# A change to a kernel

A Trainium2 kernel in raw Bass. Each change is traced through the code before it is run; then its result is given, and at the end why.

## The inputs

From the reference program:

~~~python
kernel_name = 'mk_vit_tower_d1_tok_img768_r4_52bf28'
~~~

The reference program's inputs, by name, type and shape:

~~~text
x: float32 [64, 12, 224, 224]
L0_tok_channel_weights: float32 [12, 192]
L0_attn_W_qkv: float32 [192, 576]
L0_attn_W_proj: float32 [192, 192]
L0_attn_b_proj: float32 [192]
L0_attn_proj_mat: float32 [44, 16]
L0_ffn_Wg: float32 [192, 8]
L0_ffn_W1: float32 [8, 192, 384]
L0_ffn_b1: float32 [8, 384]
L0_ffn_W2: float32 [8, 384, 192]
L0_ffn_b2: float32 [8, 192]
~~~

## The kernel

This version passes the check below. Parts that the changes do not touch are left out, as marked.

~~~python
from contextlib import ExitStack
import concourse.bass as bass
from concourse import mybir
ALU = mybir.AluOpType
ACT = mybir.ActivationFunctionType
AX = mybir.AxisListType
F32 = mybir.dt.float32
BF16 = mybir.dt.bfloat16
I32 = mybir.dt.int32
U32 = mybir.dt.uint32
F32R = mybir.dt.float32r
B, C, IMG, PATCH = 64, 12, 224, 16
NP = IMG // PATCH
TOK = NP * NP
HT = TOK // 2
NT = 2 * B
T = B * TOK
D = 192
NH, HD, M = 12, 16, 44
HM = NH * M
HALF = HM // 2
PAIRS = NH // 2
PM = 2 * M
UC = C + 1
UW = 32
WIN = 8 * UC
STEP = WIN + 2 * UC
EPS_F = 1e-4
EPS_LN = 1e-5
K6 = 6 * C
NPART = 6 * HD
NE, HID = 8, 384
GC = D + NE
ROW = D + 2
ST = 512
SQ = ST // 128
ETILES = (2 * T + NE * (ST - 1)) // ST
REG = T + ST
SPARE = 8
XROWS = NE * REG + SPARE * ST
YROWS = 2 * T + (NE + SPARE) * ST
ROWS = B * C * NP
STRIP = PATCH * IMG
XT = ROWS // 128
XS = 4
CDQ, CDK = 2 * D, 2 * D + HM
WC = 2 * D + 2 * HM
VH = 6 * C
PL = 96
KCH = 112
Q = 4
QT = NT // Q
QK = T // KCH // Q
ROUNDS = XT // XS
WORK = 10350
RING = 5
XSL = 4
PSL = 4
YSL = 4
GG = 4
def vit_block(nc, x, cw, w_qkv, w_proj, b_proj, proj, wg, w1, b1, w2, b2, out):
    with ExitStack() as ctx:
        def sb(name, shape, dt=F32):
            return ctx.enter_context(nc.sbuf_tensor(name, shape, dt))
        def sem(name):
            return ctx.enter_context(nc.semaphore(name))
        def sems(name, n):
            return [sem(f"{name}{i}") for i in range(n)]
        pooled_d = nc.dram_tensor("pooled_d", [B, C, TOK], F32).ap()
        slots_d = nc.dram_tensor("slots_d", [XROWS, ROW], F32).ap()
        y_d = nc.dram_tensor("y_d", [YROWS, D], F32).ap()
        h2 = sb("h2", [128, NT * GC])
        xt = h2[:, 0:XS * STRIP].rearrange("p (s n) -> p s n", s=XS)
        h2v = h2[0:HT, :].rearrange("p (t n) -> p t n", t=NT)
        us32 = sb("us32", [128, T // 2])
        us = us32[:, :].bitcast(BF16)
        work = sb("work", [128, WORK])
        def carve(at, rows, shape, dt=F32, of=work):
            size = 1
            for n in shape:
                size *= n
            words = (size + 1) // 2 if dt == BF16 else size
            part = of[0:rows, at:at + words]
            if dt != F32:
                part = part.bitcast(dt)
            names = [f"n{i}" for i in range(len(shape))]
            if len(shape) > 1:
                part = part.rearrange(f"p ({' '.join(names)}) -> p {' '.join(names)}",
                                      **dict(zip(names[1:], shape[1:])))
            return part, at + words
        ident = sb("ident", [128, 128])
        identb = sb("identb", [128, 128], BF16)
        negib = sb("negib", [128, 128], BF16)
# ... lines 94 to 103 left out
        uu, end = carve(0, HT, [NT, K6], BF16)
        pcr, end = carve(end, C, [T // Q])
        var1, end = carve(end, HT, [6, NT])
        pt, end = carve(XS * STRIP, HT, [NT, C], of=h2)
        gp, end = carve(end, HT, [NT, C], of=h2)
        wall, end = carve(end, C, [WC], of=h2)
        wparts, end = carve(end, C, [3, WC], BF16, of=h2)
        wqkv_s, end = carve(end, NPART, [2, 3 * D], of=h2)
        bd, end = carve(end, NPART, [HALF], of=h2)
        wpt, end = carve(end, NPART, [2, D], of=h2)
        bv, end = carve(end, NPART, [2, 6, C], of=h2)
        cw13t, end = carve(end, NPART, [2, C + 1], of=h2)
        cwct, end = carve(end, NPART, [2, C], of=h2)
        w12t, end = carve(end, NPART, [6, C], of=h2)
        wg_s, end = carve(end, NPART, [2, NE], of=h2)
        proj_s, end = carve(end, M, [6, HD], of=h2)
        strips, end = carve(end, 128, [RING, XS, NP], of=h2)
        wgc, end = carve(end, NPART, [2, NE], of=h2)
        cwm, end = carve(end, C, [2], of=h2)
        cw13, end = carve(end, C + 1, [D], of=h2)
        cwc, end = carve(end, C, [D], of=h2)
        wproj_s, end = carve(end, NPART, [2, GC], of=h2)
        km, end = carve(end, KCH, [T // KCH], of=h2)
        cwg, end = carve(end, C + 1, [GC], of=h2)
        assert end <= NT * GC
        kmx = sb("kmx", [128, 3])
        ek, end = carve(0, HT, [2, 2, HM])
# ... lines 131 to 133 left out
        dk, end = carve(end, HT, [2, 2, NH])
        kut, end = carve(end, 2 * UW, [HALF])
        sq, end = carve(end, HT, [2, 2 * D])
# ... lines 137 to 141 left out
        eqt, end = carve(end, 128, [2, PAIRS, TOK])
        rd = sb("rd", [HT, 2, NH])
        at, end = carve(end, HT, [2, 2, NH * C])
        ats = sb("ats", [128, 2, 2, TOK])
        bn = sb("bn", [HT, NT, 6])
        gs, end = carve(end, HT, [QT, NE])
        oh, end = carve(end, HT, [2, QT, NE])
        tmp, end = carve(end, HT, [QT, NE])
        ohb, end = carve(end, HT, [NE, QT], BF16)
        run, end = carve(end, HT, [NE, QT])
        rank, end = carve(end, HT, [NE, QT])
        st, end = carve(end, HT, [10, QT])
        dp, end = carve(end, HT, [QT, 2, 2])
        idx, end = carve(end, HT, [QT, 2])
        hb, end = carve(end, HT, [XSL, 2, ROW])
        hbi, end = carve(end, HT, [XSL, 2], U32)
        dsti, end = carve(end, 128, [NT, 2], I32)
        padi, end = carve(end, 128, [NE + SPARE, SQ], I32)
        tab, end = carve(end, 128, [2 * NE + ETILES], I32)
        tabf, end = carve(end, 128, [2 * NE + ETILES])
        seen, end = carve(end, HT, [NE])
        assert end <= WORK
        pad, end = carve(0, 128, [PSL, SQ, ROW], of=us32)
        cx, end = carve(end, 128, [8, NE], of=us32)
        tl, end = carve(end, 128, [2, ETILES, NE], of=us32)
        tj, end = carve(end, 128, [2, ETILES], of=us32)
        assert end <= T // 2
        where = sb("where", [1, 2 * ETILES + NE], I32)
        xtr = sb("xtr", [NPART, 2, 2, ST], F32R)
        w1r = sb("w1r", [NPART, 2, 2 * HID], F32R)
        w1t, end = carve(0, NPART, [2, 2 * HID], of=us32)
        w2t, end = carve(end, 128, [2, 3, D], of=us32)
        assert end <= T // 2
        xin, end = carve(0, 128, [2, SQ, ROW])
        b1t, end = carve(end, 128, [2, 3])
        b2t, end = carve(end, 128, [2, D])
        hid, end = carve(end, 128, [3, ST])
        ys, end = carve(end, 128, [2, SQ, D])
        ypr, end = carve(end, 128, [2, SQ, 2])
        ydst, end = carve(end, 128, [2, SQ], U32)
        assert end <= WORK
        yin, end = carve(0, HT, [YSL, GG, 2, D])
        assert end <= WORK
        p_kd = ctx.enter_context(nc.psum_tensor("p_kd", [128, 2, 512], F32))
        p_qd = ctx.enter_context(nc.psum_tensor("p_qd", [128, 2, 512], F32))
        p_qk = ctx.enter_context(nc.psum_tensor("p_qk", [128, 512], F32))
        p_m = ctx.enter_context(nc.psum_tensor("p_m", [128, 512], F32))
        p_qt = ctx.enter_context(nc.psum_tensor("p_qt", [128, 2, 512], F32))
        x_in = sems("x_in", XS)
        pooled = sems("pooled", XS)
        strip_out = [sems(f"strip_out{r}_", XS) for r in range(RING)]
        w_in = sem("w_in")
# ... lines 194 to 257 left out
        w1_ld = sems("w1_ld", 2)
        w1_hi = sem("w1_hi")
        w1_lo = sem("w1_lo")
        w2_ld = sems("w2_ld", 2)
        xt_ps = sem("xt_ps")
        xt_hi = sem("xt_hi")
        xt_done = sem("xt_done")
        hid_ps = sem("hid_ps")
# ... lines 266 to 276 left out
        GSTEPS = 46
        def gate(dve, q):
            o = GSTEPS * q
            def steps(n):
                dve.wait_ge(gate_d, o + n)
            def tt(out, a, b, op):
                dve.tensor_tensor(out, a, b, op).then_inc(gate_d, 1)
            def bc(a):
                return a.unsqueeze(2).to_broadcast([HT, QT, NE])
# ... lines 286 to 363 left out
        def token_rows(dve, n, m, s):
            dve.tensor_copy(hbi[:, s, :], idx[:, bass.ds(m, 1), :].rearrange("p a k -> p (a k)")).then_inc(hb_done, 1)
            for k in range(2):
                dve.tensor_scalar(hb[:, s, k, 0:D], h2v[:, bass.ds(n, 1), 0:D].rearrange("p a n -> p (a n)"),
                                  st[:, 8, bass.ds(m, 1)], st[:, 9, bass.ds(m, 1)], ALU.subtract, ALU.mult)\
                   .then_inc(hb_done, 1)
                dve.tensor_copy(hb[:, s, k, D:ROW], dp[:, bass.ds(m, 1), k, :].rearrange("p a n -> p (a n)"))\
                   .then_inc(hb_done, 1)
        def scatter(pool, n, s):
            pool.wait_ge(hb_done, 5 * n + 5)
            pool.sem_inc(sent, 1)
            for k in range(2):
                pool.indirect_dma_start(out=slots_d[:, :],
                                        out_offset=bass.IndirectOffsetOnAxis(ap=hbi[:, s, k:k + 1], axis=0),
                                        in_=hb[:, s, k, :], in_offset=None).then_inc(hb_out[s], 16)
        def gate_roots(act, q):
            act.wait_ge(gate_d, GSTEPS * q + 7)
            act.activation(st[:, 6, :], st[:, 5, :], ACT.Sqrt).then_inc(gate_a, 1)
            act.wait_ge(gate_d, GSTEPS * q + 26)
            act.activation(st[:, 4, :], st[:, 3, :], ACT.Exp).then_inc(gate_a, 1)
        def gate_counts(pe, q):
            pe.wait_ge(gate_d, GSTEPS * q + 25)
            chosen = ohb[:, :, :].rearrange("p e t -> p (e t)")
            pe.matmul(p_m[0:HT, 0:NE * QT], trib[0:HT, 0:HT], chosen, start=True, stop=True)
            pe.matmul(p_m[0:HT, NE * QT:2 * NE * QT], onesb[0:HT, 0:HT], chosen, start=True, stop=True)\
              .then_inc(gate_p, 1)
            pe.wait_ge(gate_d, GSTEPS * q + 39)
        LAG = B // Q + 2
# ... lines 392 to 394 left out
        with nc.Block() as block:
            @block.sync
            def _(sp):
                def load(t, s):
                    sp.dma_start(xt[:, s, :], x_v[bass.ds(t, 1)].rearrange("a p n -> (a p) n"))\
                      .then_inc(x_in[s], 16)
                def freed(s):
                    return pooled[s]
# ... lines 403 to 414 left out
                def load_rows(b, s):
                    sp.dma_start(ats[PL:PL + C, s, 1, :], pooled_d[bass.ds(b, 1)].rearrange("a c t -> (a c) t"))\
                      .then_inc(pl_in[s], 16)
# ... lines 418 to 425 left out
            def _(pool):
# ... lines 427 to 442 left out
                for par in range(2):
                    part = umask[:, :, par, :]
                    pool.affine_select(out=part, in_=part, compare_op=ALU.is_gt, fill=0.0,
                                       base=M if par == 0 else 1 - M, pattern=[[0, 3], [0, UC]],
                                       channel_multiplier=-1 if par == 0 else 1).then_inc(cst, 1)
                pool.affine_select(out=vmask[:, :], in_=vmask[:, :], compare_op=ALU.is_ge, fill=0.0,
                                   base=0, pattern=[[-HD, 6]], channel_multiplier=1).then_inc(cst, 1)
# ... lines 450 to 511 left out
                def key_features(b, s, t):
                    pool.wait_ge(dk_done, 2 * b + t + 1)
                    e = ek[:, s, t, :].rearrange("p (h m) -> p h m", m=M)
                    pool.tensor_tensor(e, e, dk[:, s, t, :].unsqueeze(2).to_broadcast([HT, NH, M]), ALU.mult)\
                        .then_inc(k1_done, 1)
                for t in range(2):
                    key_features(0, 0, t)
                def image(b, s, more=True, rows=True):
                    for t in range(2):
                        if more:
                            key_features(b + 1, 1 - s, t)
                        if rows:
                            scatter(pool, 2 * (b - LAG) + t, 2 * s + t)
# ... lines 525 to 535 left out
            def _(act):
                def store(q, r, s):
                    i = RING * q + r
                    act.wait_ge(pooled[s], i + 1)
                    act.dma_start(pooled_v[bass.ds(XS * i + s, 1)].rearrange("a p j -> (a p) j"),
                                  strips[:, r % RING, s, :]).then_inc(strip_out[r % RING][s], 16)
                def stores(q, r, first=False):
                    i = RING * q + r
                    store(q, r, 0)
# ... lines 545 to 562 left out
                act.wait_ge(setup_p, 1)
                act.copy(cwct[:, :, :], p_m[0:NPART, 0:2 * C].rearrange("p (c n) -> p c n", c=2)).then_inc(setup_a, 1)
                act.copy(cw13t[:, :, :], p_m[0:NPART, 32:32 + 2 * (C + 1)].rearrange("p (c n) -> p c n", c=2))\
                   .then_inc(setup_a, 1)
                act.copy(wpt[:, :, :], p_m[0:NPART, 64:64 + 2 * D].rearrange("p (c n) -> p c n", c=2)).then_inc(setup_a, 1)
                stores(0, 2)
                act.wait_ge(setup_p, 2)
                act.copy(wall[:, 0:2 * D], p_kd[0:C, 0, 0:2 * D]).then_inc(setup_a, 1)
                act.copy(w12t[:, :, :], p_qd[0:NPART, 0, 0:6 * C].rearrange("p (c n) -> p c n", c=6)).then_inc(setup_a, 1)
                act.mul(gram[:, :], p_qd[0:C, 1, 0:C], 1.0 / D).then_inc(setup_a, 1)
                act.copy(cwg[:, D:GC], p_qk[0:C + 1, 0:NE]).then_inc(setup_a, 1)
                for g in range(2):
                    act.copy(wproj_s[:, g, D:GC], p_qk[0:NPART, 16 + 16 * g:16 + 16 * g + NE]).then_inc(setup_a, 1)
                act.wait_ge(w_in, 96)
                act.copy(cwg[:, 0:D], cw13[:, :]).then_inc(setup_a, 1)
                act.wait_ge(setup_a, 10)
                act.wait_ge(blank, 9)
# ... lines 580 to 586 left out
                for g in range(2):
                    act.copy(wvp[0:VH, g, :], p_m[0:VH, GC * g:GC * g + GC]).then_inc(setup_a, 1)
                stores(0, 4)
                act.wait_ge(setup_d, 7)
                for r, part in enumerate((0, 1, 2, 0, 1, 0)):
                    act.dma_start(w72[C * r:C * r + C, :], wparts[:, part, :]).then_inc(w72_in, 16)
                def token_rows(q):
                    act.wait_ge(pt_ps, q + 1)
                    act.copy(pt[:, bass.ds(QT * q, QT), :], p_m[0:HT, 0:QT * C].rearrange("p (t c) -> p t c", t=QT))\
                       .then_inc(pt_cp, 1)
                    act.copy(gp[:, bass.ds(QT * q, QT), :], p_qk[0:HT, 0:QT * C].rearrange("p (t c) -> p t c", t=QT))\
                       .then_inc(pt_cp, 1)
                def split(q):
# ... lines 600 to 602 left out
                    act.wait_ge(ln1, 13 * q + 10)
                    act.copy(uu[:, t, C:2 * C], uu[:, t, 0:C]).then_inc(ln1a, 1)
                    act.copy(uu[:, t, 2 * C:3 * C], uu[:, t, 0:C]).then_inc(ln1a, 1)
                    act.wait_ge(ln1, 13 * q + 12)
                    act.copy(uu[:, t, 4 * C:5 * C], uu[:, t, 3 * C:4 * C]).then_inc(ln1a, 1)
                    for g in range(QT // GG):
                        n = QT // GG * q + g
# ... lines 610 to 624 left out
                act.wait_ge(stab, 1)
                def front(b, s, t, first=False, turn=None):
                    n = 2 * b + t
                    act.wait_ge(qk_ready, n + 1)
                    if not (first):
                        act.wait_ge(ss_done, n - 1)
                    act.activation(sq[:, t, :], p_qk[0:HT, 0:2 * D], ACT.Square).then_inc(sq_done, 1)
                    act.wait_ge(kd_ready, n + 1)
                    act.activation(ek[:, s, t, :].rearrange("p (g n) -> p g n", g=2), p_kd[0:HT, :, 0:HALF],
# ... lines 634 to 639 left out
                def tokens(b, s):
                    act.copy(u1s[:, s, :, :, 0:C], ut[:, bass.ds(2 * b, 2), :].unsqueeze(2)
                             .to_broadcast([HT, 2, 2, C])).then_inc(u1_done, 1)
                def query_exp(b, s, r):
                    act.wait_ge(qt_ps, 3 * b + r + 1)
                    act.activation(eqt[0:PM, s, 2 * r:2 * r + 2, :],
                                   p_qt[0:PM, r % 2, 0:2 * TOK].rearrange("p (a t) -> p a t", a=2),
                                   ACT.Exp).then_inc(eq_done, 1)
                def query_eps(b, s, r):
                    act.wait_ge(eq_done, 3 * b + r + 1)
                    act.activation(eqt[0:PM, s, 2 * r:2 * r + 2, :], eqt[0:PM, s, 2 * r:2 * r + 2, :], ACT.Identity,
                                   bias=epsc[0:PM, 0:1]).then_inc(eqe_done, 1)
                def turned(b, s):
                    if not (isinstance(b, int) and b < 2):
                        act.wait_ge(g_ps, b - 1)
                    act.copy(ats[0:VH, s, :, :], p_kd[0:VH, :, HALF:HALF + TOK]).then_inc(ats_done, 1)
                def rows(b):
                    act.wait_ge(g_ps, b + 1)
                    act.copy(h2v[:, bass.ds(2 * b, 2), :], p_m[0:HT, 0:2 * GC].rearrange("p (t n) -> p t n", t=2))\
                       .then_inc(h2_done, 1)
# ... lines 660 to 662 left out
                front(0, 0, 1, first=True)
                def image(b, s, first=False, more=True):
                    if more:
                        if not (isinstance(b, int) and b == 0):
# ... lines 667 to 703 left out
            def _(dve):
                def reduced(q, r, s):
                    i = RING * q + r
                    dve.wait_ge(x_in[s], 16 * i + 16)
                    if r >= RING:
                        dve.wait_ge(strip_out[r % RING][s], 16 * (q + r // RING))
                    dve.tensor_reduce(strips[:, r % RING, s, :],
                                      xt[:, s, :].rearrange("p (k j l) -> p j k l", k=PATCH, l=PATCH),
                                      AX.XY, ALU.add).then_inc(pooled[s], 1)
                def pool_tiles(q, r, first=False, then=None):
                    for s in range(XS - 1):
                        reduced(q, r, s)
                        if then is not None:
                            then(s)
                    if then is not None:
                        then(XS - 1)
# ... lines 720 to 725 left out
                dve.wait_ge(setup_d, 2)
                dve.tensor_scalar(cwc[:, :], cw13[0:C, :], cwm[:, 1:2], None, ALU.subtract).then_inc(setup_d, 1)
                pool_tiles(0, 2)
                dve.wait_ge(setup_p, 1)
# ... lines 730 to 744 left out
                dve.wait_ge(setup_d, 4)
                dve.tensor_tensor(wall[:, :], wall[:, :], wparts[:, 0, :], ALU.subtract).then_inc(setup_d, 1)
                dve.wait_ge(setup_d, 5)
                dve.tensor_copy(wparts[:, 1, :], wall[:, :]).then_inc(setup_d, 1)
                dve.wait_ge(setup_d, 6)
                dve.tensor_tensor(wparts[:, 2, :], wall[:, :], wparts[:, 1, :], ALU.subtract).then_inc(setup_d, 1)
                def normalise(q):
                    o = 13 * q
# ... lines 753 to 774 left out
                    dve.wait_ge(ln1, o + 10)
                    dve.tensor_tensor(gp[:, t, :], ut[:, t, :], uu[:, t, 0:C], ALU.subtract).then_inc(ln1, 1)
                    dve.wait_ge(ln1, o + 11)
                    dve.tensor_copy(uu[:, t, 3 * C:4 * C], gp[:, t, :]).then_inc(ln1, 1)
# ... lines 779 to 781 left out
                def key_max(q, first=0, last=QK):
                    for n in range(first, last):
                        src = (p_kd, p_qd)[n % 2]
                        dve.wait_ge(km_ps, QK * q + n + 1)
                        dve.tensor_reduce(km[:, bass.ds(QK * q + n, 1)], src[0:KCH, :, 0:HALF], AX.XY, ALU.max)\
                           .then_inc(km_cp, 1)
# ... lines 788 to 793 left out
                        def some(s):
                            k = XS * r + s
                            key_max(q, QK * k // (3 * XS), QK * (k + 1) // (3 * XS))
# ... lines 797 to 804 left out
                def squares(b, s, t):
                    dve.wait_ge(sq_done, 2 * b + t + 1)
                    dve.tensor_reduce(ss[:, s, t, :], sq[:, t, :].rearrange("p (h d) -> p h d", d=HD), AX.X, ALU.add)\
                       .then_inc(ss_done, 1)
                def query_max(b, s, t):
                    dve.wait_ge(qd_ready, 2 * b + t + 1)
                    dve.tensor_reduce(qm[:, s, t, :].rearrange("p (g h) -> p g h", g=2),
                                      p_qd[0:HT, :, 0:HALF].rearrange("p g (h m) -> p g h m", m=M),
                                      AX.X, ALU.max).then_inc(qm_done, 1)
                def shift(b, s):
# ... lines 815 to 822 left out
                    dve.wait_ge(sh_step, 6 * b + 2)
                    dve.tensor_tensor(shf[:, 1], shf[:, 0], s3[:, :, 0:NH], ALU.subtract).then_inc(sh_step, 1)
                    dve.wait_ge(sh_step, 6 * b + 3)
                    dve.tensor_copy(s3[:, :, NH:2 * NH], shf[:, 1]).then_inc(sh_step, 1)
                    dve.wait_ge(sh_step, 6 * b + 4)
                    dve.tensor_tensor(shf[:, 2], shf[:, 1], s3[:, :, NH:2 * NH], ALU.subtract).then_inc(sh_step, 1)
                    dve.wait_ge(sh_step, 6 * b + 5)
                    dve.tensor_copy(s3[:, :, 2 * NH:3 * NH], shf[:, 2]).then_inc(sh_step, 1)
                def spread(b, s):
                    if not (isinstance(b, int) and b < 2):
                        dve.wait_ge(att_ps, b - 1)
                    dve.wait_ge(ku_ps, b + 1)
                    for g in range(2):
                        at0 = g * (3 * WIN + 2 * UC)
                        src = p_m[0:PM, 0:3 * 2 * UW].rearrange("p (a g c) -> p a g c", a=3, g=2)[:, :, g, 0:UC]
                        dve.tensor_tensor(
                            kuw[0:PM, s, at0:at0 + 3 * STEP].rearrange("p (a w) -> p a w", a=3)[:, :, 0:2 * UC]
                            .rearrange("p a (e c) -> p a e c", e=2),
                            src.unsqueeze(2).to_broadcast([PM, 3, 2, UC]), umask[:, :, :, :], ALU.mult)\
                           .then_inc(kuw_done, 1)
                def statistics(b):
                    dve.wait_ge(h2_done, b + 1)
                    for t in range(2):
                        dve.bn_stats(bn[:, bass.ds(2 * b + t, 1), :].rearrange("p a n -> p (a n)"),
                                     h2v[:, bass.ds(2 * b + t, 1), 0:D].rearrange("p a n -> p (a n)"))\
                           .then_inc(bn_done, 1)
                def shifted(b):
                    dve.wait_ge(sh_ps, b + 1)
                    dve.tensor_copy(sht[0:3 * NH, :], p_qd[0:3 * NH, 0, HALF:HALF + TOK]).then_inc(sht_done, 1)
                for t in range(2):
                    squares(0, 0, t)
# ... lines 854 to 856 left out
                def send(b, s, t, part):
                    if part is not None:
                        n = 2 * (b - LAG) + t
                        if not (isinstance(b, int) and b < LAG + 2):
                            dve.wait_ge(hb_out[2 * s + t], 16 * (b - s - LAG))
                        token_rows(dve, n, n - QT * part, 2 * s + t)
                def image(b, s, first=False, more=True, part=None):
                    if more:
                        squares(b + 1, 1 - s, 0)
# ... lines 866 to 911 left out
            def _(pe):
# ... lines 913 to 991 left out
                def front(b, t, turned=None):
# ... lines 993 to 995 left out
                    if not fresh:
                        pe.wait_ge(sq_done, n)
                    pe.matmul(p_qk[0:HT, 0:2 * D], u, w72[:, 0:2 * D], start=True, stop=True).then_inc(qk_ready, 1)
                    if not fresh:
                        pe.wait_ge(ek_done, n)
# ... lines 1001 to 1016 left out
                def turn_rows(b, s):
                    pe.wait_ge(at_done, 2 * b + 2)
                    for t in range(2):
                        for g in range(2):
                            mm = pe.transpose(p_kd[0:VH, g, HALF + HT * t:HALF + HT * t + HT],
                                              at[:, s, t, VH * g:VH * g + VH], ident[0:HT, 0:HT])
                    return mm
                def queries(b, s, r):
                    u = us[:, bass.ds(TOK * b, TOK)]
                    for a in range(2):
                        p = 2 * r + a
                        pe.matmul(p_qt[0:PM, r % 2, TOK * a:TOK * a + TOK], w72[:, CDQ + PM * p:CDQ + PM * p + PM], u,
                                  start=True, stop=False)
                        mm = pe.matmul(p_qt[0:PM, r % 2, TOK * a:TOK * a + TOK], ind3[:, PM * p:PM * p + PM], sht[:, :],
                                       start=False, stop=True)
                    mm.then_inc(qt_ps, 1)
                def channel_keys(b, s):
                    pe.wait_ge(k1_done, 2 * b + 2)
                    pe.wait_ge(u1_done, b + 1)
                    for g in range(2):
                        for t in range(2):
                            pe.matmul(p_m[UW * g:UW * g + UW, 0:HALF], u1s[:, s, t, g, :],
                                      ek[:, s, t, HALF * g:HALF * g + HALF], start=(t == 0), stop=(t == 1))
                    for t in range(2):
                        mm = pe.matmul(p_m[0:2 * UW, HALF:HALF + 1], u1s[:, s, t, :, :].rearrange("p g c -> p (g c)"),
                                       epsc[0:HT, 0:1], start=(t == 0), stop=(t == 1))
                    mm.then_inc(kut_ps, 1)
                def key_channels(b):
                    pe.wait_ge(cst, 19)
                    pe.wait_ge(kut_done, b + 1)
                    for a in range(3):
                        mm = pe.transpose(p_m[0:PM, 2 * UW * a:2 * UW * (a + 1)], kut[:, PM * a:PM * a + PM],
                                          ident[0:2 * UW, 0:2 * UW])
                    mm.then_inc(ku_ps, 1)
                def attend(b, s):
                    pe.wait_ge(kuw_done, 2 * b + 2)
                    pe.wait_ge(eqe_done, 3 * b + 3)
                    for t in range(2):
                        for p in range(PAIRS):
                            col = NH * UC * t + (0 if p < 3 else 4 * UC)
                            mm = pe.matmul(p_qt[0:HT, 1, col:col + WIN], eqt[:, s, p, HT * t:HT * t + HT],
                                           kuw[:, s, WIN * p:WIN * p + WIN], start=(p == 0), stop=(p == PAIRS - 1),
                                           skip_group_check=True)
                    mm.then_inc(att_ps, 1)
                def project(b, s):
                    pe.wait_ge(ats_done, b + 1)
                    pe.wait_ge(pl_in[s], 8 * (b - s) + 16)
                    for t in range(2):
                        pe.matmul(p_m[0:HT, GC * t:GC * t + GC], ats[:, s, 0, HT * t:HT * t + HT], wvp[:, 0, :],
                                  start=True, stop=False)
                        mm = pe.matmul(p_m[0:HT, GC * t:GC * t + GC], ats[:, s, 1, HT * t:HT * t + HT],
                                       wvp[:, 1, :], start=False, stop=True)
                    mm.then_inc(g_ps, 1)
                def turn_shift(b):
                    pe.wait_ge(sh_step, 6 * b + 6)
                    for t in range(2):
                        mm = pe.matmul(p_qd[0:3 * NH, 0, HALF + HT * t:HALF + HT * t + HT], s3[:, t, :],
                                       negib[0:HT, 0:HT], start=True, stop=True)
                    mm.then_inc(sh_ps, 1)
# ... lines 1076 to 1078 left out
                turn_shift(0)
                def image(b, s, first=False, more=True):
                    if more:
                        front(b + 1, 0)
# ... lines 1083 to 1127 left out
        with nc.Block() as block:
# ... lines 1129 to 1132 left out
                def set_pad(n, s):
                    pool.tensor_copy(pad[:, s, :, D:D + 1], padi[:, bass.ds(n, 1), :].rearrange("p a q -> p q a"))\
                        .then_inc(pad_set, 1)
# ... lines 1136 to 1147 left out
            def _(sp):
                def send_pad(n, row):
                    sp.wait_ge(pad_set, n + 1)
                    sp.dma_start(slots_d[bass.ds(row, ST), :].rearrange("(p q) n -> p q n", q=SQ),
                                 pad[:, n % PSL, :, :]).then_inc(pad_out[n % PSL], 16)
# ... lines 1153 to 1155 left out
                for n in range(NE):
                    send_pad(SPARE + n, sp.value_load(where[0:1, 2 * ETILES + n:2 * ETILES + n + 1],
                                                      min_val=0, max_val=NE * REG - ST))
                for s in range(PSL):
                    sp.wait_ge(pad_out[s], 16 * (NE + SPARE) // PSL)
            @block.scalar
            def _(act):
                gate_roots(act, Q - 1)
            @block.tensor
            def _(pe):
                gate_counts(pe, Q - 1)
            @block.vector
            def _(dve):
                gate(dve, Q - 1)
                def steps(n):
                    dve.wait_ge(gate_d, GSTEPS * Q + n)
                def tt(out, a, b, op):
                    dve.tensor_tensor(out, a, b, op).then_inc(gate_d, 1)
# ... lines 1174 to 1176 left out
                big = float(1 << 23)
                dve.tensor_scalar(c[:, 0, :], cnt, 1.0 / ST, (ST - 1) / (2.0 * ST), ALU.mult, ALU.add).then_inc(gate_d, 1)
                steps(1)
                dve.tensor_scalar(c[:, 1, :], c[:, 0, :], big, None, ALU.add).then_inc(gate_d, 1)
                steps(2)
                dve.tensor_scalar(c[:, 2, :], c[:, 1, :], big, None, ALU.subtract).then_inc(gate_d, 1)
                steps(3)
                dve.tensor_tensor_scan(c[:, 3, :], c[:, 2, :], ones[0:HT, 0:NE], 0.0, ALU.add, ALU.mult).then_inc(gate_d, 1)
                dve.tensor_scalar(c[:, 4, :], c[:, 2, :], -float(ST), float(REG), ALU.mult, ALU.add).then_inc(gate_d, 1)
                steps(5)
                done = tl[0:HT, 0]
# ... lines 1188 to 1194 left out
                dve.tensor_reduce(tj[0:HT, 1], tl[0:HT, 1], AX.X, ALU.add).then_inc(gate_d, 1)
                dve.tensor_scalar(where[:, ETILES:2 * ETILES], tj[0:1, 0], NE - 1.0, None, ALU.min).then_inc(gate_d, 1)
                steps(10)
                dve.scalar_tensor_tensor(out=where[:, 0:ETILES], in0=number[0:1], scalar=float(ST), in1=tj[0:1, 1],
                                         op0=ALU.mult, op1=ALU.add).then_inc(gate_d, 1)
                tt(where[:, 2 * ETILES:], cnt[0:1], tabf[0:1, NE:2 * NE], ALU.add)
                steps(12)
                with dve.Fori(NT // XSL // Q * (Q - 1), NT // XSL) as i:
                    for s in range(XSL):
                        dve.wait_ge(hb_out[s], 32 * i)
                        token_rows(dve, XSL * i + s, XSL * i + s - QT * (Q - 1), s)
        with nc.Block() as block:
            @block.sync
            def _(sp):
                def place(n):
                    return (sp.value_load(where[0:1, bass.ds(n, 1)], min_val=0, max_val=XROWS - ST),
                            sp.value_load(where[0:1, bass.ds(n + ETILES, 1)], min_val=0, max_val=NE - 1))
                def load_x(row, s):
                    sp.dma_start(xin[:, s, :, :], slots_d[bass.ds(row, ST), :].rearrange("(p q) n -> p q n", q=SQ))\
                      .then_inc(x_ld[s], 16)
                def load_w1(e, s):
                    sp.dma_start(w1t[:, s, :].rearrange("p (c n) -> p c n", c=2),
                                 w1[bass.ds(e, 1)].rearrange("a (c p) n -> (a p) c n", p=NPART))\
                      .then_inc(w1_ld[s], 16)
                def load_w2(e, s):
                    sp.dma_start(b1t[:, s, :], b1[bass.ds(e, 1)].rearrange("a (m p) -> (a p) m", p=128),
                                 allow_slow_non_contiguous=True).then_inc(w2_ld[s], 16)
                    sp.dma_start(w2t[:, s, :, :], w2[bass.ds(e, 1)].rearrange("a (m p) n -> (a p) m n", p=128))\
                      .then_inc(w2_ld[s], 16)
                    sp.dma_start(b2t[:, s, :], b2[bass.ds(e, 1)].to_broadcast([128, D]))\
                      .then_inc(w2_ld[s], 16)
                for s in range(2):
                    row, e = place(s)
                    load_x(row, s)
                    load_w1(e, s)
                    load_w2(e, s)
                with sp.Fori(1, ETILES // 2) as i:
                    for s in range(2):
                        row, e = place(2 * i + s)
                        sp.wait_ge(ypr_done, 2 * i + s - 1)
                        sp.sem_inc(begun, 1)
                        load_x(row, s)
                        sp.wait_ge(w1_lo, 2 * i + s - 1)
                        sp.sem_inc(begun, 1)
                        load_w1(e, s)
                        sp.wait_ge(ys_b, 2 * i + s - 1)
                        sp.sem_inc(begun, 1)
                        load_w2(e, s)
            @block.tensor
            def _(pe):
                def turn(n, i, s, first=False):
                    pe.wait_ge(x_ld[s], 16 * i + 16)
                    if not first:
                        pe.wait_ge(xt_done, 2 * n)
                    for c in range(2):
                        for q in range(SQ):
                            mm = pe.transpose(p_kd[0:NPART, c, 128 * q:128 * q + 128],
                                              xin[:, s, q, NPART * c:NPART * c + NPART], ident[:, :])
                    mm.then_inc(xt_ps, 1)
                PARTS = ((0, 0), (0, 1), (1, 0))
                def hidden(n, first=False):
                    pe.wait_ge(w1_lo, n + 1)
                    pe.wait_ge(xt_done, 2 * n + 2)
                    for m in range(3):
                        if not first:
                            pe.wait_ge(hid_done, 3 * n + m - 2)
                        for k in range(6):
                            c, (a, b) = k // 3, PARTS[k % 3]
                            mm = pe.matmul((p_qk, p_m, p_qd[:, 0, :])[m][:, :],
                                           w1r[:, a, HID * c + 128 * m:HID * c + 128 * m + 128],
                                           xtr[:, b, c, :], start=(k == 0), stop=(k == 5))
                        mm.then_inc(hid_ps, 1)
                def output(n, i, s, first=False):
                    pe.wait_ge(w2_ld[s], 48 * i + 48)
                    pe.wait_ge(hid_done, 3 * n + 3)
                    if not first:
                        pe.wait_ge(ys_b, n)
                    for q in range(SQ):
                        for m in range(3):
                            mm = pe.matmul(p_qt[:, q // 2, D * (q % 2):D * (q % 2) + D],
                                           hid[:, m, 128 * q:128 * q + 128], w2t[:, s, m, :],
                                           start=(m == 0), stop=(m == 2))
                    mm.then_inc(ys_ps, 1)
                turn(0, 0, 0, first=True)
                hidden(0, first=True)
                turn(1, 0, 1)
                output(0, 0, 0, first=True)
                with pe.Fori(0, ETILES // 2 - 1) as i:
                    for s in range(2):
                        n = 2 * i + s + 1
                        hidden(n)
                        turn(n + 1, i + 1, s)
                        output(n, i + s, 1 - s)
                hidden(ETILES - 1)
                output(ETILES - 1, ETILES // 2 - 1, 1)
            @block.scalar
            def _(act):
                def tile(n, i, s):
                    act.wait_ge(w2_ld[s], 48 * i + 48)
                    for m in range(3):
                        act.wait_ge(hid_ps, 3 * n + m + 1)
                        act.activation(hid[:, m, :], (p_qk, p_m, p_qd[:, 0, :])[m][:, :], ACT.Gelu,
                                       bias=b1t[:, s, m:m + 1]).then_inc(hid_done, 1)
                def highs(n, first=False):
                    act.wait_ge(xt_ps, n + 1)
                    if not first:
                        act.wait_ge(hid_ps, 3 * n)
                    for c in range(2):
                        act.copy(xtr[:, 0, c, :], p_kd[0:NPART, c, :]).then_inc(xt_hi, 1)
                def weight_high(n, i, s, first=False):
                    act.wait_ge(w1_ld[s], 16 * i + 16)
                    if not first:
                        act.wait_ge(hid_ps, 3 * n)
                    act.copy(w1r[:, 0, :], w1t[:, s, :]).then_inc(w1_hi, 1)
                weight_high(0, 0, 0, first=True)
                highs(0, first=True)
                tile(0, 0, 0)
                highs(1)
                weight_high(1, 0, 1)
                with act.Fori(0, ETILES // 2 - 1) as i:
                    for s in range(2):
                        n = 2 * i + s + 2
                        tile(n - 1, i + s, 1 - s)
                        highs(n)
                        weight_high(n, i + 1, s)
                tile(ETILES - 1, ETILES // 2 - 1, 1)
            @block.vector
            def _(dve):
                def turned(n, s, first=False):
                    dve.wait_ge(xt_ps, n + 1)
                    for c in range(2):
                        dve.wait_ge(xt_hi, 2 * n + c + 1)
                        dve.tensor_tensor(xtr[:, 1, c, :], p_kd[0:NPART, c, :], xtr[:, 0, c, :].bitcast(F32),
                                          ALU.subtract).then_inc(xt_done, 1)
                    if not first:
                        dve.wait_ge(ys_done, n - 1)
                    dve.tensor_copy(ypr[:, s, :, :], xin[:, s, :, D:ROW]).then_inc(ypr_done, 1)
                def weight_low(n, s):
                    dve.wait_ge(w1_hi, n + 1)
                    dve.tensor_tensor(w1r[:, 1, :], w1t[:, s, :], w1r[:, 0, :].bitcast(F32), ALU.subtract)\
                       .then_inc(w1_lo, 1)
                def results(n, i, s, first=False):
                    dve.wait_ge(ys_ps, n + 1)
                    if not first:
                        dve.wait_ge(ys_out[s], 64 * i)
                    dve.wait_ge(ypr_done, n + 1)
                    dve.tensor_copy(ydst[:, s, :], ypr[:, s, :, 0]).then_inc(ydst_done, 1)
                    y = ys[:, s, :, :]
                    dve.tensor_tensor(y.rearrange("p (g q) n -> p g q n", g=2),
                                      p_qt[:, :, 0:2 * D].rearrange("p g (q n) -> p g q n", q=2),
                                      b2t[:, s, :].unsqueeze(1).unsqueeze(1).to_broadcast([128, 2, 2, D]), ALU.add)\
                       .then_inc(ys_b, 1)
                weight_low(0, 0)
                turned(0, 0, first=True)
                turned(1, 1, first=True)
                weight_low(1, 1)
                results(0, 0, 0, first=True)
                turned(2, 0)
                weight_low(2, 0)
                results(1, 0, 1, first=True)
                with dve.Fori(1, ETILES // 2 - 1) as i:
                    for s in range(2):
                        turned(2 * i + s + 1, 1 - s)
# ... lines 1358 to 1364 left out
            def _(pool):
                with pool.Fori(0, ETILES // 2) as i:
                    for s in range(2):
# ... lines 1368 to 1370 left out
                        pool.tensor_tensor(ys[:, s, :, :], ys[:, s, :, :],
                                           ypr[:, s, :, 1:2].to_broadcast([128, SQ, D]), ALU.mult)\
                            .then_inc(ys_done, 1)
                        pool.wait_ge(ys_done, n + 1)
                        pool.sem_inc(sent, 1)
                        for q in range(SQ):
                            pool.indirect_dma_start(
                                out=y_d[:, :], out_offset=bass.IndirectOffsetOnAxis(ap=ydst[:, s, q:q + 1], axis=0),
# ... lines 1379 to 1383 left out
        with nc.Block() as block:
            @block.sync
            def _(sp):
                def load(g, s):
                    for t in range(GG):
                        sp.dma_start(yin[:, s, t, :, :],
                                     y_v[bass.ds(GG * g + t, 1)].rearrange("a k p n -> (a p) k n"))\
                          .then_inc(yin_ld[s], 16)
                for s in range(YSL):
                    load(s, s)
                with sp.Fori(1, NT // GG // YSL) as i:
                    for s in range(YSL):
                        sp.wait_ge(sum1, YSL * i + s - YSL + 1)
                        load(YSL * i + s, s)
            @block.vector
            def _(dve):
                with dve.Fori(0, NT // GG // YSL) as i:
                    for s in range(YSL):
                        g = YSL * i + s
                        dve.wait_ge(yin_ld[s], 16 * GG * (i + 1))
                        rows = h2v[:, bass.ds(GG * g, GG), 0:D]
                        dve.tensor_tensor(yin[:, s, :, 0, :], yin[:, s, :, 0, :], yin[:, s, :, 1, :], ALU.add)\
                           .then_inc(sum0, 1)
                        dve.wait_ge(sum0, g + 1)
                        dve.tensor_tensor(rows, rows, yin[:, s, :, 0, :], ALU.add).then_inc(sum1, 1)
            @block.scalar
            def _(act):
                with act.Fori(0, NT // GG) as g:
                    act.wait_ge(sum1, g + 1)
                    act.dma_start(out_v[bass.ds(GG * g, GG)].rearrange("t p n -> p t n"),
                                  h2v[:, bass.ds(GG * g, GG), 0:D]).then_inc(o_out, 16)
                act.wait_ge(o_out, 16 * (NT // GG))
_INS = ['x', 'L0_tok_channel_weights', 'L0_attn_W_qkv', 'L0_attn_W_proj', 'L0_attn_b_proj', 'L0_attn_proj_mat',
        'L0_ffn_Wg', 'L0_ffn_W1', 'L0_ffn_b1', 'L0_ffn_W2', 'L0_ffn_b2']
_OUTS = [((64, 196, 192), 'float32')]
def kernel(**inputs):
# ... lines 1420 to 1425 left out
    for name in _INS:
        a = _np.ascontiguousarray(inputs[name])
        arrays[f"in_{name}_dram"] = a
        args.append(nc.dram_tensor(f"in_{name}_dram", a.shape, _mybir.dt.from_np(a.dtype), kind="ExternalInput").ap())
    for i, (shape, dtype) in enumerate(_OUTS):
        dt = _mybir.dt.from_np(_np.dtype(dtype))
        args.append(nc.dram_tensor(f"out_{i}_dram", shape, dt, kind="ExternalOutput").ap())
# ... lines 1433 to 1437 left out
~~~

## The check

Each version is built for the chip and then run in the instruction-level simulator with its race detector on. The run must end, and the outputs must be finite and agree with the reference within bounds. A version can fail by a data race, a semaphore race, a deadlock, NaN or inf, wrong values, a read of memory that it has not written, or a refusal by the build. The simulator fills memory that was never written with NaN and refuses most reads of bytes that still belong to an earlier tile. The race detector takes semaphore waits and drains, with what follows from them, as order. Queue order serves between TensorE's matmuls and transposes, except in the row-tile case below; on another engine it does not order a compute instruction's write after an earlier compute instruction's read, whatever the distance. It also counts as data races, when nothing orders them, two engines on one PSUM bank and 32-partition quadrant, reads included; two matmuls from different row tiles of one tiling mode into one bank and quadrant; and two Pool instructions in which different Q7 cores both read or both write the same 16 partitions, the cores being counted from each operand's start partition. A wait on an engine's compute instruction covers its earlier compute instructions. Most reads of SBUF or PSUM bytes last written under another tensor's name are refused, padding included.

## Change 1, to the kernel above

~~~diff
--- before.py
+++ after.py
@@ -58,6 +58,7 @@
 PSL = 4
 YSL = 4
 GG = 4
+DB = D - 128
 def vit_block(nc, x, cw, w_qkv, w_proj, b_proj, proj, wg, w1, b1, w2, b2, out):
     with ExitStack() as ctx:
         def sb(name, shape, dt=F32):
@@ -167,9 +168,9 @@
         tj, end = carve(end, 128, [2, ETILES], of=us32)
         assert end <= T // 2
         where = sb("where", [1, 2 * ETILES + NE], I32)
-        xtr = sb("xtr", [NPART, 2, 2, ST], F32R)
-        w1r = sb("w1r", [NPART, 2, 2 * HID], F32R)
-        w1t, end = carve(0, NPART, [2, 2 * HID], of=us32)
+        xtr = sb("xtr", [128, 2, 2, ST], F32R)
+        w1r = sb("w1r", [128, 2, 2 * HID], F32R)
+        w1t, end = carve(0, 128, [2, 2 * HID], of=us32)
         w2t, end = carve(end, 128, [2, 3, D], of=us32)
         assert end <= T // 2
         xin, end = carve(0, 128, [2, SQ, ROW])
@@ -1213,9 +1214,10 @@
                     sp.dma_start(xin[:, s, :, :], slots_d[bass.ds(row, ST), :].rearrange("(p q) n -> p q n", q=SQ))\
                       .then_inc(x_ld[s], 16)
                 def load_w1(e, s):
-                    sp.dma_start(w1t[:, s, :].rearrange("p (c n) -> p c n", c=2),
-                                 w1[bass.ds(e, 1)].rearrange("a (c p) n -> (a p) c n", p=NPART))\
-                      .then_inc(w1_ld[s], 16)
+                    rows = w1[bass.ds(e, 1)].rearrange("a k n -> (a k) n")
+                    sp.dma_start(w1t[:, s, 0:HID], rows[0:128, :]).then_inc(w1_ld[s], 16)
+                    for half in range(2):
+                        sp.dma_start(w1t[DB * half:DB * half + DB, s, HID:2 * HID], rows[128:D, :]).then_inc(w1_ld[s], 16)
                 def load_w2(e, s):
                     sp.dma_start(b1t[:, s, :], b1[bass.ds(e, 1)].rearrange("a (m p) -> (a p) m", p=128),
                                  allow_slow_non_contiguous=True).then_inc(w2_ld[s], 16)
@@ -1234,7 +1236,7 @@
                         sp.wait_ge(ypr_done, 2 * i + s - 1)
                         sp.sem_inc(begun, 1)
                         load_x(row, s)
-                        sp.wait_ge(w1_lo, 2 * i + s - 1)
+                        sp.wait_ge(w1_lo, 4 * i + 2 * s - 2)
                         sp.sem_inc(begun, 1)
                         load_w1(e, s)
                         sp.wait_ge(ys_b, 2 * i + s - 1)
@@ -1246,24 +1248,26 @@
                     pe.wait_ge(x_ld[s], 16 * i + 16)
                     if not first:
                         pe.wait_ge(xt_done, 2 * n)
-                    for c in range(2):
-                        for q in range(SQ):
-                            mm = pe.transpose(p_kd[0:NPART, c, 128 * q:128 * q + 128],
-                                              xin[:, s, q, NPART * c:NPART * c + NPART], ident[:, :])
+                    for q in range(SQ):
+                        pe.transpose(p_kd[:, 0, 128 * q:128 * q + 128], xin[:, s, q, 0:128], ident[:, :])
+                    for q in range(SQ):
+                        mm = pe.transpose(p_kd[0:DB, 1, 128 * q:128 * q + 128], xin[:, s, q, 128:D], ident[:, :])
                     mm.then_inc(xt_ps, 1)
-                PARTS = ((0, 0), (0, 1), (1, 0))
                 def hidden(n, first=False):
-                    pe.wait_ge(w1_lo, n + 1)
+                    pe.wait_ge(w1_lo, 2 * n + 2)
                     pe.wait_ge(xt_done, 2 * n + 2)
+                    pe.wait_ge(xt_hi, 3 * n + 3)
                     for m in range(3):
                         if not first:
                             pe.wait_ge(hid_done, 3 * n + m - 2)
-                        for k in range(6):
-                            c, (a, b) = k // 3, PARTS[k % 3]
-                            mm = pe.matmul((p_qk, p_m, p_qd[:, 0, :])[m][:, :],
-                                           w1r[:, a, HID * c + 128 * m:HID * c + 128 * m + 128],
-                                           xtr[:, b, c, :], start=(k == 0), stop=(k == 5))
-                        mm.then_inc(hid_ps, 1)
+                        dst = (p_qk, p_m, p_qd[:, 0, :])[m][:, :]
+                        head = slice(128 * m, 128 * m + 128)
+                        tail = slice(HID + 128 * m, HID + 128 * m + 128)
+                        pe.matmul(dst, w1r[:, 0, head], xtr[:, 0, 0, :], start=True, stop=False)
+                        pe.matmul(dst, w1r[:, 0, head], xtr[:, 1, 0, :], start=False, stop=False)
+                        pe.matmul(dst, w1r[:, 1, head], xtr[:, 0, 0, :], start=False, stop=False)
+                        pe.matmul(dst, w1r[:, 0, tail], xtr[:, 0, 1, :], start=False, stop=False)
+                        pe.matmul(dst, w1r[0:DB, 0, tail], xtr[0:DB, 1, 1, :], start=False, stop=True).then_inc(hid_ps, 1)
                 def output(n, i, s, first=False):
                     pe.wait_ge(w2_ld[s], 48 * i + 48)
                     pe.wait_ge(hid_done, 3 * n + 3)
@@ -1299,10 +1303,12 @@
                     act.wait_ge(xt_ps, n + 1)
                     if not first:
                         act.wait_ge(hid_ps, 3 * n)
-                    for c in range(2):
-                        act.copy(xtr[:, 0, c, :], p_kd[0:NPART, c, :]).then_inc(xt_hi, 1)
+                    act.copy(xtr[:, 0, 0, :], p_kd[:, 0, :]).then_inc(xt_hi, 1)
+                    act.copy(xtr[0:DB, 0, 1, :], p_kd[0:DB, 1, :]).then_inc(xt_hi, 1)
+                    act.wait_ge(xt_hi, 3 * n + 2)
+                    act.copy(xtr[DB:2 * DB, 0, 1, :], xtr[0:DB, 0, 1, :].bitcast(F32)).then_inc(xt_hi, 1)
                 def weight_high(n, i, s, first=False):
-                    act.wait_ge(w1_ld[s], 16 * i + 16)
+                    act.wait_ge(w1_ld[s], 48 * i + 48)
                     if not first:
                         act.wait_ge(hid_ps, 3 * n)
                     act.copy(w1r[:, 0, :], w1t[:, s, :]).then_inc(w1_hi, 1)
@@ -1323,16 +1329,19 @@
                 def turned(n, s, first=False):
                     dve.wait_ge(xt_ps, n + 1)
                     for c in range(2):
-                        dve.wait_ge(xt_hi, 2 * n + c + 1)
-                        dve.tensor_tensor(xtr[:, 1, c, :], p_kd[0:NPART, c, :], xtr[:, 0, c, :].bitcast(F32),
+                        dve.wait_ge(xt_hi, 3 * n + c + 1)
+                        rows = slice(0, 128 if c == 0 else DB)
+                        dve.tensor_tensor(xtr[rows, 1, c, :], p_kd[rows, c, :], xtr[rows, 0, c, :].bitcast(F32),
                                           ALU.subtract).then_inc(xt_done, 1)
                     if not first:
                         dve.wait_ge(ys_done, n - 1)
                     dve.tensor_copy(ypr[:, s, :, :], xin[:, s, :, D:ROW]).then_inc(ypr_done, 1)
                 def weight_low(n, s):
                     dve.wait_ge(w1_hi, n + 1)
-                    dve.tensor_tensor(w1r[:, 1, :], w1t[:, s, :], w1r[:, 0, :].bitcast(F32), ALU.subtract)\
+                    dve.tensor_tensor(w1r[:, 1, 0:HID], w1t[:, s, 0:HID], w1r[:, 0, 0:HID].bitcast(F32), ALU.subtract)\
                        .then_inc(w1_lo, 1)
+                    dve.tensor_tensor(w1r[DB:2 * DB, 0, HID:2 * HID], w1t[DB:2 * DB, s, HID:2 * HID],
+                                      w1r[DB:2 * DB, 0, HID:2 * HID].bitcast(F32), ALU.subtract).then_inc(w1_lo, 1)
                 def results(n, i, s, first=False):
                     dve.wait_ge(ys_ps, n + 1)
                     if not first:
~~~

### Trace

**1. Diff, hunk by hunk.**
- `DB = D - 128` = 64.
- `xtr`, `w1r`, `w1t` go from 96 to 128 partitions, with unchanged free sizes.
- `load_w1`: three DMAs replace one, so `w1_ld[s]` rises by 48 per tile.
- SP wait on `w1_lo` becomes `4*i + 2*s - 2`.
- `turn`: K split 128 + 64, into `p_kd` bank 0 (128 partitions) and bank 1 (64 partitions).
- `hidden`: waits `w1_lo` 2n+2, `xt_done` 2n+2, `xt_hi` 3n+3; five matmuls per m instead of six.
- `highs`: three copies, so `xt_hi` rises by 3 per tile.
- `weight_high`: waits 48i+48.
- `turned`: waits 3n+c+1 on row-limited operands.
- `weight_low`: two subtractions, so `w1_lo` rises by 2 per tile; the second is in place in `w1r[64:128, 0, 384:768]`.

**2. Space and shapes.** A tile reserves its bytes on all 128 partitions anyway, so wider `xtr` and `w1r` add nothing per partition. `w1t` remains 2·768 = 1536 words at offset 0 of `us32`, which has 128 rows. `w2t` still starts at 1536. No growth.

**3. Are all bytes of `w1t` loaded?** `rows` is [192, 384]. DMA one fills partitions 0–127, columns 0–383 with K rows 0–127. The two `half` DMAs put K rows 128–191 into partitions 0–63 and 64–127, columns 384–767. The whole [128, 768] slice is written before `act.copy(w1r[:, 0, :], w1t[:, s, :])`, because ACT waits 48i+48: s=0, i=0 gives 48 from three DMAs; i=1 gives 96. The dynamic index sits on an axis of size 1 that merges with k, and the slice afterwards adds a constant offset. Destination pieces are disjoint.

**4. Do partitions 96–127 of `us32` clash with earlier users?** The preceding block's `pad` spans 128 partitions over the same words. SP itself ends with `sp.wait_ge(pad_out[s], ...)` on each slot before it issues these loads, and the `pad_set` waits stand before the sends. The DVE scratch `cx`, `tl`, `tj` begins at word 4·4·194 = 3104, above 1536. The new partitions have the same column history as the old ones in that block. Everything is under the name `us32`.

**5. Can `load_w1` overwrite a slot too early?** Tile n = 2i+s reuses the slot of tile n−2, whose two `weight_low` steps finish at `w1_lo` = 2(n−1) = 4i+2s−2. Trip i=1: s=0 waits 2, s=1 waits 4. ETILES = 29176 // 512 = 56, so at i=27, s=1, n=55 the wait is 108, and tile 53 ends at 108. `weight_low` itself waits for `w1_hi`, so the ACT read is covered too. The same chain places a later round's `w1_ld` increments after ACT's wait of the earlier round: 48i+48 is met only by the intended three.

**6. Transposes.** `xin[:, s, q, 0:128]` gives [128,128] into bank 0. `xin[:, s, q, 128:192]` gives [64,128] into `p_kd[0:64, 1, ...]`. Four of 128 columns fill 512. The last one increments `xt_ps`; the Trainium skill's TensorE page says matmuls complete in program order, so it covers all eight.

Reuse of `p_kd`: PE waits `xt_done` 2n, both subtractions of tile n−1. The second of them waited for `xt_hi` ≥ 3(n−1)+2, after both ACT reads of PSUM. The third ACT copy touches only SBUF, so missing it here does no harm.

**7. Bank conflict between ACT and DVE on `p_kd`?** DVE c=0 reads bank 0 after `xt_hi` 3n+1, when ACT's bank 0 read is done and ACT may be in bank 1. DVE c=1 reads bank 1 after 3n+2. The third copy reads `xtr[0:DB, 0, 1, :]`, not PSUM. No overlap in a bank.

**8. The duplicated x rows.** `act.copy(xtr[DB:2 * DB, 0, 1, :], xtr[0:DB, 0, 1, :].bitcast(F32))` reads what ACT wrote just before. Is that ordered? `act.wait_ge(xt_hi, 3 * n + 2)` stands between: n=0 waits 2, n=1 waits 5, n=55 waits 167, each needing the second copy of that tile. The operands start at partitions 0 and 64, quadrant starts, each 64 rows. DVE reads only rows 0–63 of this part, and two reads do not conflict. PE waits for 3n+3, hence the third copy.

**9. Overwrites of `xtr`.** `highs(n)` waits `hid_ps` 3n, the end of `hidden(n-1)`, before all three copies. DVE writes `xtr[rows, 1, c]` after `xt_hi` ≥ 3n+1, which implies the same wait. For n=1, ACT waits 3, after all five matmuls for every m. `hidden(n-1)` had itself waited for both `xt_done` steps, so DVE's reads of the old high rows are also finished.

**10. In-place `weight_low`.** Input and output are the same elements of `w1r[64:128, 0, 384:768]`. The first subtraction touches `w1r[:, 1, 0:384]` and reads `w1r[:, 0, 0:384]`, disjoint from the second's output, so no wait between them is required. Both SBUF inputs of the second start in partition 64, so the different-quadrant hang does not apply. ACT's next `weight_high(n)` waits `hid_ps` 3n; `hidden(n-1)` waited `w1_lo` 2n, both subtractions of tile n−1. So ACT's rewrite is ordered after DVE's write and PE's reads.

**11. Algebra and unwritten reads in `hidden`.** Head: Wh·Xh + Wh·Xl + Wl·Xh over K 0–127. Tail matmul four: rows 0–63 give Wh·Xh, rows 64–127 give Wl·Xh, since those rows hold W − Wh and the duplicated Xh. Tail matmul five: `w1r[0:DB, 0, tail]` by `xtr[0:DB, 1, 1, :]` gives Wh·Xl. That is the same set of products as before. `w1r[:, 1, 384:768]` and `xtr[64:128, 1, 1, :]` are never written, but no operand names them. The outputs are F32R, so high parts are rounded as before; copying an already rounded value again leaves it unchanged.

**12. Mixed K into one bank.** Matmul five uses K=64 at row 0, the others K=128. Does this count as different row tiles of one tiling mode? There is only one 64-row tile position, 0, and the full-array matmuls are another mode. Groups open with `start=True` only on the first and close on the fifth, which increments `hid_ps` once per m. The next tile's start in the bank waits for `hid_done`. The Trainium skill does not give a rule against this mix.

**13. Cycles?** ACT runs `weight_high(0)`, `highs(0)`, `tile(0)`, `highs(1)`, `weight_high(1)`. Its new self-wait depends on earlier ACT work only. DVE's `weight_low(0)`, `turned(0)` feed `hidden(0)` with `w1_lo`=2, `xt_done`=2, and ACT's `highs(0)` with `xt_hi`=3. `turn(1)` waits `xt_done` 2; `turned(1)` needs `xt_hi` 4 and 5, after `hid_ps` 3. SP needs 2 for its first looped load. All are reachable. The tail of DVE's loop is left out and its calls are unchanged by the diff.

**14. Weighing.** No fault was found. The riskiest access is PE's read of the partition-shifted copy in `xtr[64:128, 0, 1, :]`, closed by `pe.wait_ge(xt_hi, 3 * n + 3)`. The residual doubt is the K=64 F32R matmul in a K=128 group. The forecast is that the version passes.

Verdict before the run: it passes the check (chance of passing: 90 in 100).

### Result

The version passed the check. It also gave the right result on a Trainium2 chip.

## Why change 1 passed

A near version failed with a data race:

~~~text
PsumBankConflict: PSUM bank conflict (core 0): DVE READ(p_kd) and the earlier Activation READ(p_kd) both use PSUM bank 1, partitions 0-31, and nothing orders them: the earlier instruction is Activation instruction #1436 and engine DVE is only synchronized with Activation instructions through #1435.
Prior Instruction I-8051 : ACT TensorCopy out=[dt.float32r@xtr_set+131584:[[2048, 64], [1, 512]]] in=[dt.float32@p_kd_set+512:[[1024, 64], [1, 512]]]  update:S[xt_hi]++1
[cut]
~~~

From that version to this one:

~~~diff
--- before.py
+++ after.py
@@ -1306,5 +1306,6 @@
                     act.copy(xtr[:, 0, 0, :], p_kd[:, 0, :]).then_inc(xt_hi, 1)
                     act.copy(xtr[0:DB, 0, 1, :], p_kd[0:DB, 1, :]).then_inc(xt_hi, 1)
-                    act.copy(xtr[DB:2 * DB, 0, 1, :], p_kd[0:DB, 1, :]).then_inc(xt_hi, 1)
+                    act.wait_ge(xt_hi, 3 * n + 2)
+                    act.copy(xtr[DB:2 * DB, 0, 1, :], xtr[0:DB, 0, 1, :].bitcast(F32)).then_inc(xt_hi, 1)
                 def weight_high(n, i, s, first=False):
                     act.wait_ge(w1_ld[s], 48 * i + 48)
~~~

The weak point is PSUM bank 1 of `p_kd`, which ACT and DVE both read. DVE's c=1 subtraction waits `xt_hi` 3n+2, so it is ordered only after ACT's second copy. The third copy, which fills rows 64–127 of the high part, may run at the same time. It is safe because it reads SBUF: `act.copy(xtr[DB:2 * DB, 0, 1, :], xtr[0:DB, 0, 1, :].bitcast(F32))`. The line before it, `act.wait_ge(xt_hi, 3 * n + 2)`, orders that read after ACT's own write. PE waits `xt_hi` 3n+3 before using the rows.

The near version's third copy read `p_kd[0:DB, 1, :]`. Its message shows that instruction: output offset 131584 = 64·2048 + 512, partition 64, part `[0, 1]`, input `p_kd_set+512`, bank 1. It is ACT #1436, while DVE was synchronized only through #1435, likely the second copy, which 3n+2 covers.

The deciding rule is that two engines on one bank and quadrant need an order, reads included. The message and the PSUM page both state it. That page measured ScalarE-read with VectorE-read collisions as real errors with wrong data, so the near version would likely be harmed on a chip (not run).

The trace in hindsight. The forecast was right. Step 7 decided it: the third copy reads `xtr`, not PSUM, so 3n+2 suffices for DVE. Step 8 closed the ACT self-dependency and step 6 the reuse of `p_kd`.

Recounted: ETILES 56, the `w1_lo` wait 108 at i=27, s=1, the `xt_hi` wait 167 at n=55, and 3104 words for `pad`.

Step 13 touches the DVE loop's left-out tail, and step 4's "same column history" was not fully shown by printed lines. The result settles step 12's doubt about the K=64 matmul inside a K=128 group, in the simulator and on the chip for this kernel.

To carry over. When a copy is added on one engine beyond the count at which another engine is released, check whether it still reads the shared PSUM bank and quadrant; if it reads SBUF that the same engine just wrote instead, check for a wait on that write.
